# Softmax inverse sums: 32×32 block transpose on the vector engine and row-contiguous stores to the DRAM staging buffer

A Trainium2 kernel in raw Bass, reviewed for correctness before it was run.

## The reference

~~~python
import numpy as np
import jax
import jax.numpy as jnp
def _softmax(x, axis=-1):
    return jax.nn.softmax(x, axis=axis)
def _gelu(x):
    return jax.nn.gelu(x, approximate=True)
def _silu(x):
    return jax.nn.silu(x)
def _sigmoid(x):
    return jax.nn.sigmoid(x)
def _layernorm(x, axis=-1, eps=1e-05):
    m = jnp.mean(x, axis=axis, keepdims=True)
    v = jnp.var(x, axis=axis, keepdims=True)
    return (x - m) / jnp.sqrt(v + eps)
def _scatter_add(tgt, idx, src, axis=0):
    return tgt.at[idx].add(src)
def _segment_sum(src, seg, n):
    return jax.ops.segment_sum(src, seg, n)
kernel_name = 'mk_xattn_ffn_d1_seqx_r2_6e24f9'
def setup_inputs(seed: int=0):
    np.random.seed(seed)
    _w = jnp.asarray
    def _rec_inputs():
        import jax
        import jax.numpy as jnp
        _rk = jax.random.key(seed)
        x = 7.22e-05 + 1 * jax.random.normal(jax.random.fold_in(_rk, 1), (16, 512, 1024), jnp.float32)
        _lenS = 512 - jax.random.randint(jax.random.fold_in(_rk, 7), (16,), 0, max(1, 512 // 4) + 1, jnp.int32)
        _lenS2 = 512 - jax.random.randint(jax.random.fold_in(_rk, 8), (16,), 0, max(1, 512 // 4) + 1, jnp.int32)
        _ctx_512P = jax.random.normal(jax.random.fold_in(_rk, 11), (16, 16, 256), jnp.float32)
        _ctx_512c = jax.random.dirichlet(jax.random.fold_in(_rk, 511), 0.3 * jnp.ones((16,), jnp.float32), (16, 512))
        _ctx_512t = jnp.einsum('bsk,bkd->bsd', _ctx_512c, _ctx_512P)
        _ctx_512t = _ctx_512t * jax.lax.rsqrt(jnp.mean(jnp.square(_ctx_512t)) + 1e-12) * 0.953939
        ctx_512 = -0.000514642 + 1.00011 * (_ctx_512t + 0.3 * jax.random.normal(jax.random.fold_in(_rk, 611), (16, 512, 256), jnp.float32))
        return (x, ctx_512)
    x, ctx_512 = _rec_inputs()
    def _L0_xattn_setup():
        import jax, jax.numpy as jnp
        import numpy as np
        import math
        D_MODEL = 1024
        N_HEADS = 16
        N_GROUPS = 4
        HEADS_PER_GROUP = N_HEADS // N_GROUPS
        HEAD_DIM = D_MODEL // N_HEADS
        B, S = (2, 1024)
        key = jax.random.key(seed)
        k1, k2, k3, k4, k5 = jax.random.split(key, 5)
        q = jax.random.normal(k1, (B, S, D_MODEL), dtype=jnp.float32)
        k = jax.random.normal(k2, (B, S, N_GROUPS * HEAD_DIM), dtype=jnp.float32)
        v = jax.random.normal(k3, (B, S, N_GROUPS * HEAD_DIM), dtype=jnp.float32)
        lim = 1.0 / math.sqrt(D_MODEL)
        Wc = jax.random.uniform(k4, (D_MODEL, D_MODEL), minval=-lim, maxval=lim, dtype=jnp.float32)
        bc = jax.random.uniform(k5, (D_MODEL,), minval=-lim, maxval=lim, dtype=jnp.float32)
        return {'q': q, 'k': k, 'v': v, 'Wc': Wc, 'bc': bc}
    _L0_xattn_all = _L0_xattn_setup()
    _L0_xattn_in = {k: v for k, v in _L0_xattn_all.items() if k in ('Wc', 'bc')}
    del _L0_xattn_all
    def _L0_ffn_setup():
        import jax, jax.numpy as jnp
        import numpy as np
        TOP_K = 8
        NUM_EXPERTS = 32
        key = jax.random.key(seed)
        k1, k2, k3, k4, k5 = jax.random.split(key, 5)
        B, S, D, M, E = (4, 512, 1024, 384, NUM_EXPERTS)
        return {'hidden_states': jax.random.normal(k1, (B, S, D), dtype=jnp.float32), 'gate_kernel': jax.random.normal(k2, (D, E), dtype=jnp.float32) * 0.02, 'gate_proj': jax.random.normal(k3, (E, D, M), dtype=jnp.float32) * 0.02, 'up_proj': jax.random.normal(k4, (E, D, M), dtype=jnp.float32) * 0.02, 'down_proj': jax.random.normal(k5, (E, M, D), dtype=jnp.float32) * 0.02}
    _L0_ffn_all = _L0_ffn_setup()
    _L0_ffn_in = {k: v for k, v in _L0_ffn_all.items() if k in ('gate_kernel', 'gate_proj', 'up_proj', 'down_proj')}
    del _L0_ffn_all
    return {'x': x, 'ctx_512': ctx_512, 'L0_xattn_Wc': _L0_xattn_in['Wc'], 'L0_xattn_bc': _L0_xattn_in['bc'], 'L0_ffn_gate_kernel': _L0_ffn_in['gate_kernel'], 'L0_ffn_gate_proj': _L0_ffn_in['gate_proj'], 'L0_ffn_up_proj': _L0_ffn_in['up_proj'], 'L0_ffn_down_proj': _L0_ffn_in['down_proj']}
def reference(x, ctx_512, L0_xattn_Wc, L0_xattn_bc, L0_ffn_gate_kernel, L0_ffn_gate_proj, L0_ffn_up_proj, L0_ffn_down_proj):
    import jax
    import jax.numpy as jnp
    def _L0_xattn_ref(q, k, v, Wc, bc):
        import jax, jax.numpy as jnp
        import numpy as np
        import math
        D_MODEL = 1024
        N_HEADS = 16
        N_GROUPS = 4
        HEADS_PER_GROUP = N_HEADS // N_GROUPS
        HEAD_DIM = D_MODEL // N_HEADS
        B, S = (2, 1024)
        b, s, _ = q.shape
        qh = q.reshape(b, s, N_GROUPS, HEADS_PER_GROUP, HEAD_DIM).transpose(0, 2, 3, 1, 4)
        kh = k.reshape(b, s, N_GROUPS, HEAD_DIM).transpose(0, 2, 1, 3)
        vh = v.reshape(b, s, N_GROUPS, HEAD_DIM).transpose(0, 2, 1, 3)
        scale = 1.0 / math.sqrt(HEAD_DIM)
        scores = jnp.einsum('bghsd,bgtd->bghst', qh, kh) * scale
        probs = jax.nn.softmax(scores, axis=-1)
        out = jnp.einsum('bghst,bgtd->bghsd', probs, vh)
        out = out.transpose(0, 3, 1, 2, 4).reshape(b, s, D_MODEL)
        return out @ Wc.T + bc
    def _L0_ffn_ref(hidden_states, gate_kernel, gate_proj, up_proj, down_proj):
        import jax, jax.numpy as jnp
        import numpy as np
        TOP_K = 8
        NUM_EXPERTS = 32
        B, S, D = hidden_states.shape
        T = B * S
        x2d = hidden_states.reshape(T, D)
        router_logits = x2d @ gate_kernel
        routing_weights = jax.nn.softmax(router_logits, axis=-1)
        routing_weights, selected_experts = jax.lax.top_k(routing_weights, TOP_K)
        routing_weights = routing_weights / jnp.sum(routing_weights, axis=-1, keepdims=True)
        flat_experts = selected_experts.reshape(-1)
        sort_idx = jnp.argsort(flat_experts)
        token_rows = sort_idx // TOP_K
        sorted_inputs = jnp.take(x2d, token_rows, axis=0)
        group_sizes = jnp.bincount(flat_experts, length=NUM_EXPERTS).astype(jnp.int32)
        w0 = jax.lax.ragged_dot(sorted_inputs, gate_proj, group_sizes, preferred_element_type=jnp.float32)
        w1 = jax.lax.ragged_dot(sorted_inputs, up_proj, group_sizes, preferred_element_type=jnp.float32)
        inter = jax.nn.silu(w0) * w1
        expert_out = jax.lax.ragged_dot(inter, down_proj, group_sizes, preferred_element_type=jnp.float32)
        unsorted = jnp.take(expert_out, jnp.argsort(sort_idx), axis=0)
        per_token = unsorted.reshape(T, TOP_K, D)
        output = jnp.einsum('BKE,BK->BE', per_token.astype(jnp.float32), routing_weights.astype(jnp.float32))
        return output.reshape(B, S, D)
    x = x + _L0_xattn_ref(_layernorm(x, axis=-1), ctx_512, ctx_512, L0_xattn_Wc, L0_xattn_bc)
    x = x + _L0_ffn_ref(_layernorm(x, axis=-1), L0_ffn_gate_kernel, L0_ffn_gate_proj, L0_ffn_up_proj, L0_ffn_down_proj)
    return x
_drawn_inputs = setup_inputs
def setup_inputs(seed=0):
    import zlib
    import numpy as np
    out = dict(_drawn_inputs(seed))
    spreads = {}
    factors = {'L0_xattn_bc': 3.327}
    for name, (base, spread) in spreads.items():
        noise = np.random.default_rng([zlib.crc32(name.encode()), seed]).standard_normal(out[name].shape)
        drawn = base * np.exp(spread * noise) if base else spread * noise
        out[name] = jnp.asarray(drawn.astype(out[name].dtype))
    for name, factor in factors.items():
        out[name] = (out[name] * factor).astype(out[name].dtype)
    return out
~~~

## The kernel before

This version passed the check below.

Parts that the change does not touch are left out, as marked.

~~~python
import concourse.bass as bass
from concourse import mybir
from contextlib import ExitStack
F32 = mybir.dt.float32
F32R = mybir.dt.float32r
BF16 = mybir.dt.bfloat16
I32 = mybir.dt.int32
U32 = mybir.dt.uint32
ALU = mybir.AluOpType
ACT = mybir.ActivationFunctionType
AX = mybir.AxisListType
P = 128
EPS = 1e-5
TOP_K = 8
HEAD_DIM = 64
GROUP_HEADS = 4
SLOT_ROWS = 512
SHORT, HALF_TILE = 384, 256
DMA_RING = 8192
def wait(eng, sem, value):
    if isinstance(value, int) and value <= 0:
        return
    eng.wait_ge(sem, value)
class Chain:
    def __init__(self, eng, sem, before):
        self.eng, self.sem, self.before, self.n = eng, sem, before, 0
    def then(self, instruction):
        instruction.then_inc(self.sem, 1)
        self.n += 1
        self.eng.wait_ge(self.sem, self.before + self.n)
def moe_block(nc, x, ctx_in, Wc, bc, gate_w, gate_proj, up_proj, down_proj, out):
    B, S, D = x.shape
    CD = ctx_in.shape[2]
    E, _, M = gate_proj.shape
    T = B * S
    DC = D // P
    MC = M // P
    TC = ctx_in.shape[1] // P
    SC = S // P
    H = D // HEAD_DIM
    G = H // GROUP_HEADS
    HALF = 512
    NH = D // HALF
    TILES = T // P
    PAD_ROW = T
    TABLE_PAD = E * T
    TABLE_ROWS = TABLE_PAD + SLOT_ROWS
    QUARTERS = SLOT_ROWS // P
    MOST_TILES = (T * TOP_K + E * (SLOT_ROWS - 1)) // SLOT_ROWS
    LEAST_TILES = (T * TOP_K + SLOT_ROWS - 1) // SLOT_ROWS
    SCHED_COLS = (MOST_TILES + 2 + P - 1) // P
    SCHED = SCHED_COLS * P
    assert CD == G * HEAD_DIM and TC * P == 512 and S == 512 and QUARTERS == 4
    x_rows = x.rearrange("b s d -> (b s) d")
    ctx_v = ctx_in.rearrange("b (c p) d -> p b c d", p=P)
    down_v = down_proj.rearrange("e (c p) d -> e p c d", p=P)
    inv_dram = nc.dram_tensor("inverse_sums", (2, GROUP_HEADS, P), F32, kind="Internal").ap()
    xn_dram = nc.dram_tensor("xn_rows", (T + SLOT_ROWS, D), F32, kind="Internal").ap()
    table = nc.dram_tensor("slot_table", (TABLE_ROWS, 2), I32, kind="Internal").ap()
    sched_dram = nc.dram_tensor("tile_schedule", (SCHED, 4), I32, kind="Internal").ap()
    top = ExitStack()
    with top:
        def sb(ctx, name, shape, dt):
            return ctx.enter_context(nc.sbuf_tensor(name, shape, dt))
        def sem(name):
            return top.enter_context(nc.semaphore(name))
        banks = [top.enter_context(nc.psum_tensor(f"bank{n}", [P, 512], F32)) for n in range(8)]
        ident = sb(top, "ident", [P, P], F32)
        slot_base = sb(top, "slot_base", [P, E], F32)
        expert_base = sb(top, "expert_base", [P, E], F32)
        attention_mem = ExitStack()
        with attention_mem:
            WcT_hi = sb(attention_mem, "WcT_hi", [P, DC, D], F32R)
            WcT_lo = sb(attention_mem, "WcT_lo", [P, DC, D], F32R)
            ident_r = sb(attention_mem, "ident_r", [P, P], F32R)
            before_bf = sb(attention_mem, "before_bf", [P, P], BF16)
            ones_bf = sb(attention_mem, "ones_bf", [P, P], BF16)
            gate_sb = sb(attention_mem, "gate_sb", [P, DC, E], F32)
            bias_row = sb(attention_mem, "bias_row", [P, D], F32)
            iota_e = sb(attention_mem, "iota_e", [P, E], F32)
            token_id = sb(attention_mem, "token_id", [P, 1], F32)
            setup_stage(nc, sb, sem, banks, Wc, bc, gate_w, xn_dram, table, out, ident, ident_r, before_bf,
                        ones_bf, gate_sb, bias_row, iota_e, token_id, slot_base, expert_base, WcT_hi, WcT_lo,
                        D=D, DC=DC, E=E, T=T, TABLE_ROWS=TABLE_ROWS)
            x_t = [sb(attention_mem, f"x_t{n}", [P, D], F32) for n in range(SC)]
            xn = sb(attention_mem, "xn", [P, D], F32)
            xq = sb(attention_mem, "xq", [P, H, 2, HEAD_DIM], F32R)
            qT = [sb(attention_mem, f"qT{n}", [P, H, P], F32R) for n in range(2)]
            ctx_sb = sb(attention_mem, "ctx_sb", [P, TC, CD], F32)
            v = sb(attention_mem, "v", [P, TC, G, 2, HEAD_DIM], F32R)
            kT = sb(attention_mem, "kT", [P, G, 512], F32R)
            kT_swapped = sb(attention_mem, "kT_swapped", [P, G, 512], F32R)
            probs = [sb(attention_mem, f"probs{n}", [P, 512], F32) for n in range(4)]
            pT_hi = [sb(attention_mem, f"pT_hi{n}", [P, TC, GROUP_HEADS, P], F32R) for n in range(2)]
            pT_lo = [sb(attention_mem, f"pT_lo{n}", [P, TC, GROUP_HEADS, P], F32R) for n in range(2)]
            oT_hi = sb(attention_mem, "oT_hi", [P, DC, P], F32R)
            oT_lo = sb(attention_mem, "oT_lo", [P, DC, P], F32R)
            o_low = sb(attention_mem, "o_low", [HEAD_DIM, 512], F32)
            o_sum = sb(attention_mem, "o_sum", [P, 2, P], F32)
            o_norm = sb(attention_mem, "o_norm", [P, 2, P], F32)
            inv_wide = [sb(attention_mem, f"inv_wide{n}", [P, 2, P], F32) for n in range(2)]
            x2 = sb(attention_mem, "x2", [P, D], F32)
            xn2 = sb(attention_mem, "xn2", [P, D], F32)
            xn2T = sb(attention_mem, "xn2T", [P, DC, P], F32)
            neg_max = sb(attention_mem, "neg_max", [P, H], F32)
            row_sum = sb(attention_mem, "row_sum", [P, H], F32)
            row_inv = sb(attention_mem, "row_inv", [P, H], F32)
            bn1 = sb(attention_mem, "bn1", [P, 2, 6], F32)
            mv1 = sb(attention_mem, "mv1", [P, 2], F32)
            ln1 = sb(attention_mem, "ln1", [P, 8], F32)
            bn2 = sb(attention_mem, "bn2", [P, 2, 6], F32)
            mv2 = sb(attention_mem, "mv2", [P, 2], F32)
            ln2 = sb(attention_mem, "ln2", [P, 8], F32)
            VAR, ROOT, ERR, ROOT2, SCALE, SHIFT = range(6)
            NEWTON_STEPS = 3
            FACTOR_STEPS = 2 + 2 * NEWTON_STEPS
            ROOT_SEED = float(0x5f3759df)
            logits = sb(attention_mem, "logits", [P, E], F32)
            top_v = sb(attention_mem, "top_v", [P, TOP_K], F32)
            top_i = sb(attention_mem, "top_i", [P, TOP_K], U32)
            top_f = sb(attention_mem, "top_f", [P, TOP_K], F32)
            neg_top = sb(attention_mem, "neg_top", [P, 1], F32)
            top_e = sb(attention_mem, "top_e", [P, TOP_K], F32)
            top_s = sb(attention_mem, "top_s", [P, 1], F32)
            top_inv = sb(attention_mem, "top_inv", [P, 1], F32)
            hot = sb(attention_mem, "hot", [P, TOP_K, E], F32)
            hot_pos = sb(attention_mem, "hot_pos", [P, TOP_K, E], F32)
            chosen = sb(attention_mem, "chosen", [P, E], BF16)
            pos = sb(attention_mem, "pos", [P, E], F32)
            slot_i = sb(attention_mem, "slot_i", [P, TOP_K], I32)
            entry = sb(attention_mem, "entry", [P, TOP_K, 2], I32)
            S_BANK, PT_BANK, O_BANK, MISC = banks[0:2], banks[2:4], banks[4:6], banks[6:8]
            x_in = [sem(f"x_in{s}") for s in range(SC)]
            ctx_loaded = sem("ctx_loaded")
            x2_stored = sem("x2_stored")
            xn2_stored = sem("xn2_stored")
            table_written = sem("table_written")
            ln1_chain, stats1, pool1_chain, ln1_ready = sem("ln1_chain"), sem("stats1"), sem("pool1_chain"), sem("ln1_ready")
            xn_ready, xq_hi_ready, xq_ready, xbias_ready = sem("xn_ready"), sem("xq_hi_ready"), sem("xq_ready"), sem("xbias_ready")
            qt_done, qt_copied = sem("qt_done"), sem("qt_copied")
            vhi_ready, vlo_ready, kt_done = sem("vhi_ready"), sem("vlo_ready"), sem("kt_done")
            kt_copied, kts_copied = sem("kt_copied"), sem("kts_copied")
            scores_done, max_ready, exp_ready = sem("scores_done"), sem("max_ready"), sem("exp_ready")
            inverse_stored, inverse_wide, onorm_ready = sem("inverse_stored"), sem("inverse_wide"), sem("onorm_ready")
            inverse_ready = sem("inverse_ready")
            pt_done, pthi_copied, ptlo_copied = sem("pt_done"), sem("pthi_copied"), sem("ptlo_copied")
            pv_done, olow_copied, osum_ready = sem("pv_done"), sem("olow_copied"), sem("osum_ready")
            othi_ready, otlo_ready = sem("othi_ready"), sem("otlo_ready")
            wo_done, x2_ready, back_chain, stats2 = sem("wo_done"), sem("x2_ready"), sem("back_chain"), sem("stats2")
            ln2_chain = sem("ln2_chain")
            pool2_chain, ln2_ready, xn2_ready = sem("pool2_chain"), sem("ln2_ready"), sem("xn2_ready")
            xt2_done, xt2_copied, router_done, logits_copied = sem("xt2_done"), sem("xt2_copied"), sem("router_done"), sem("logits_copied")
            top_ready, topexp_ready, chosen_ready, rank_done = sem("top_ready"), sem("topexp_ready"), sem("chosen_ready"), sem("rank_done")
            rank_copied, entry_ready = sem("rank_copied"), sem("entry_ready")
            fence = {n: sem(f"fence_{n}") for n in ("dve", "pool", "sp")}
            BACK_STEPS = 12
            AHEAD = 3
            INVERT = {4 * g + 2: g for g in range(G)}
            OUT_SUM = {0: (1, 2), 4: (1, 3), 8: (0, 0), 12: (0, 1)}
            OUT_SPLIT = {h + 1: back_group for h, back_group in OUT_SUM.items()}
            PROJECT = {1: ((0, 0, 2),), 2: ((0, 2, 4),), 3: ((0, 4, 6),), 4: ((1, 0, 2),), 5: ((1, 2, 5),),
                       6: ((0, 6, 8),), 7: ((1, 5, 8),)}
            NEXT_STATS, NEXT_NORM, NEXT_SPLIT, NEXT_QUERIES = (1, 2), 5, 6, (9, 10, 11, 12)
            RESIDUAL, STATS2, NORM2, TRANSPOSE2, ROUTER = (7, 8), (8, 9), 12, (13, 14), 15
            CHOOSE, RANKS, PLACE = (0, 1), 3, (3, 5)
            SCATTERS = {8: (0,), 11: (1,), 12: (2,), 13: (3, 4), 14: (5, 6), 15: (7,)}
            FIRST_TILE_VALUES, FIRST_TILE_KEYS = {0: 2, 4: 3}, {2: 2, 6: 3}
            LAST_TILE_VALUES, LAST_TILE_KEYS = {8: 0, 12: 1}, {10: 0, 14: 1}
            class Tile:
                def __init__(self, b, s):
                    self.b, self.s, self.i = b, s, b * SC + s
                    known = isinstance(b, int)
                    self.back1 = not (known and self.i < 1)
                    self.back2 = not (known and self.i < 2)
                    self.next = not (known and self.i == TILES - 1)
                    if s < SC - 1:
                        self.next_b, self.next_s = b, s + 1
                    else:
                        self.next_b, self.next_s = b + 1, 0
            def all_tiles(eng, tile):
                for s in range(SC):
                    tile(Tile(0, s))
                with eng.Fori(1, B - 1) as b:
                    for s in range(SC):
                        tile(Tile(b, s))
                for s in range(SC):
                    tile(Tile(B - 1, s))
            def values_and_keys_at(t, h):
                due = []
                if t.s == 0:
                    due += [(t.b, plan[h], plan is FIRST_TILE_VALUES) for plan in (FIRST_TILE_VALUES, FIRST_TILE_KEYS) if h in plan]
                if t.s == SC - 1 and t.next:
                    due += [(t.b + 1, plan[h], plan is LAST_TILE_VALUES) for plan in (LAST_TILE_VALUES, LAST_TILE_KEYS) if h in plan]
                return due
            block = attention_mem.enter_context(nc.Block())
            @block.sync
            def _(sp):
                def store(j):
                    sp.wait_ge(x2_ready, 2 * j + 2)
                    sp.dma_start(out[bass.ds(j * P, P), :], x2[:, :]).then_inc(x2_stored, 16)
                    sp.wait_ge(xn2_ready, j + 1)
                    sp.dma_start(xn_dram[bass.ds(j * P, P), :], xn2[:, :]).then_inc(xn2_stored, 16)
                def load_ctx(b):
                    wait(sp, vlo_ready, G * b)
                    sp.dma_start(ctx_sb[:, :, :], ctx_v[:, bass.ds(b, 1), :, :].rearrange("p b c d -> p (b c) d")
                                 ).then_inc(ctx_loaded, 16)
                def load_x(i, s):
                    wait(sp, x2_ready, 2 * (i - SC) + 2)
                    sp.dma_start(x_t[s][:, :], x_rows[bass.ds(i * P, P), :]).then_inc(x_in[s], 16)
                def hold(semaphore, value):
                    sp.wait_ge(semaphore, value)
                    sp.sem_inc(fence["sp"], 1)
                def widen_inverse(i, g):
                    n = G * i + g
                    heads = slice(GROUP_HEADS * g, GROUP_HEADS * (g + 1))
                    hold(inverse_ready, n + 1)
                    wait(sp, inverse_wide, 32 * (n - 1))
                    with nc.allow_non_contiguous_dma(reason="512 numbers"):
                        sp.dma_start(inv_dram[g % 2].rearrange("h q -> q h"), row_inv[:, heads]).then_inc(inverse_stored, 16)
                    hold(inverse_stored, 16 * n + 16)
                    wait(sp, onorm_ready, n - 1)
                    for r in range(2):
                        sp.dma_start(inv_wide[g % 2][HEAD_DIM * r:HEAD_DIM * (r + 1), :, :],
                                     inv_dram[g % 2].rearrange("(a two) q -> two a q", two=2)[r:r + 1, :, :].to_broadcast([HEAD_DIM, 2, P])
                                     ).then_inc(inverse_wide, 16)
                def tile(t):
                    if not (isinstance(t.i, int) and t.i >= TILES - 2):
                        load_x(t.i + 2, (t.s + 2) % SC)
                    if t.back2:
                        store(t.i - 2)
                    if t.s == 2 and not (isinstance(t.b, int) and t.b == B - 1):
                        load_ctx(t.b + 1)
                    for g in range(G):
                        widen_inverse(t.i, g)
                for n in range(2):
                    load_x(n, n)
                load_ctx(0)
                all_tiles(sp, tile)
                store(TILES - 2)
                store(TILES - 1)
                sp.wait_ge(x2_stored, 16 * TILES)
                sp.wait_ge(xn2_stored, 16 * TILES)
            @block.gpsimd
            def _(pool):
                def hold(semaphore, value):
                    if isinstance(value, int) and value <= 0:
                        return
                    pool.wait_ge(semaphore, value)
                    pool.sem_inc(fence["pool"], 1)
                def factors(f, mv, scale, chain, before, signal):
                    def column(n):
                        return f[:, n:n + 1]
                    count = before
                    def step(instruction):
                        nonlocal count
                        instruction.then_inc(chain, 1)
                        count += 1
                        hold(chain, count)
                    step(pool.tensor_scalar(column(VAR), mv[:, 1:2], EPS, None, ALU.add))
                    step(pool.tensor_scalar(column(ROOT).bitcast(I32), column(VAR).bitcast(I32), -0.5, ROOT_SEED, ALU.mult, ALU.add))
# ... lines 261 to 267 left out
                def factors1(i):
                    hold(stats1, i + 1)
                    hold(xn_ready, i)
                    factors(ln1, mv1, HEAD_DIM ** -0.5, pool1_chain, FACTOR_STEPS * i, ln1_ready)
                def queries_lo(i, s):
                    hold(xq_hi_ready, i + 1)
                    pool.tensor_tensor(xq[:, :, 1, :], xn[:, :].rearrange("p (h d) -> p h d", d=HEAD_DIM),
                                       xq[:, :, 0, :].bitcast(F32), ALU.subtract).then_inc(xq_ready, 1)
                    pool.tensor_tensor(x_t[s][:, :], x_t[s][:, :], bias_row[:, :], ALU.add).then_inc(xbias_ready, 1)
                def factors2(j):
                    hold(stats2, j + 1)
                    hold(xn2_ready, j)
                    factors(ln2, mv2, 1.0, pool2_chain, FACTOR_STEPS * j, ln2_ready)
                def normalise_out(i, g):
                    n = G * i + g
                    hold(osum_ready, 2 * n + 2)
                    hold(inverse_wide, 32 * n + 32)
                    hold(otlo_ready, n)
                    pool.tensor_tensor(o_norm[:, :, :], o_sum[:, :, :], inv_wide[g % 2][:, :, :], ALU.mult
                                       ).then_inc(onorm_ready, 1)
                def scatter(j, ks):
                    if ks[0] == 0:
                        hold(entry_ready, j + 1)
                    for k in ks:
                        pool.indirect_dma_start(
# ... lines 293 to 317 left out
            def _(act):
# ... lines 319 to 340 left out
                def exponent(i, h):
                    act.wait_ge(max_ready, H * i + h + 1)
                    wait(act, pt_done, H * i + h - 3)
                    if h % GROUP_HEADS == 0:
                        wait(act, inverse_ready, G * (i - 1) + h // GROUP_HEADS + 1)
                    act.activation(probs[h % 4][:, :], S_BANK[h % 2][:, :], ACT.Exp, bias=neg_max[:, h:h + 1],
                                   accum_out=row_sum[:, h:h + 1]).then_inc(exp_ready, 1)
                def copy_probs_hi(i, h):
                    g, k = divmod(h, GROUP_HEADS)
                    act.wait_ge(pt_done, H * i + h + 1)
                    if k == 0:
# ... lines 352 to 424 left out
                normalise2(TILES - 1)
                for n in range(2):
                    copy_xn2(TILES - 1, n)
                top_exponent(TILES - 1)
            @block.vector
            def _(dve):
                def statistics(n, sum_chain, before, bn, mv, rows, signal):
                    dve.bn_stats(bn[:, n, :], rows[:, n * HALF:(n + 1) * HALF]).then_inc(sum_chain, 1)
                    if n == 1:
                        dve.wait_ge(sum_chain, before + 2)
                        dve.sem_inc(fence["dve"], 1)
                        dve.bn_aggr(mv[:, :], bn[:, :, :]).then_inc(signal, 1)
                def statistics1(i, s, n):
                    if n == 0:
                        dve.wait_ge(x_in[s], (i - s) * (16 // SC) + 16)
                        wait(dve, ln1_ready, 2 * i)
                    statistics(n, ln1_chain, 2 * i, bn1, mv1, x_t[s], stats1)
                def values_lo(b, g):
                    dve.wait_ge(vhi_ready, G * b + g + 1)
                    dve.tensor_tensor(v[:, :, g, 1, :], ctx_sb[:, :, g * HEAD_DIM:(g + 1) * HEAD_DIM],
                                      v[:, :, g, 0, :].bitcast(F32), ALU.subtract).then_inc(vlo_ready, 1)
                def copy_keys_swapped(b, g):
                    dve.wait_ge(kt_copied, G * b + g + 1)
                    for to, at in ((0, HEAD_DIM), (HEAD_DIM, 0)):
                        dve.tensor_copy(kT_swapped[to:to + HEAD_DIM, g, :], O_BANK[g % 2][at:at + HEAD_DIM, :]
                                        ).then_inc(kts_copied, 1)
                def maximum(i, h):
                    dve.wait_ge(scores_done, H * i + h + 1)
                    dve.tensor_reduce(neg_max[:, h:h + 1], S_BANK[h % 2][:, :], AX.X, ALU.max, negate=True
                                      ).then_inc(max_ready, 1)
                def invert(i, g):
                    heads = slice(GROUP_HEADS * g, GROUP_HEADS * (g + 1))
                    dve.wait_ge(exp_ready, H * i + GROUP_HEADS * (g + 1))
                    wait(dve, inverse_stored, 16 * (G * (i - 1) + g + 1))
                    dve.reciprocal(row_inv[:, heads], row_sum[:, heads]).then_inc(inverse_ready, 1)
                def copy_probs_lo(i, h):
                    g, k = divmod(h, GROUP_HEADS)
                    dve.wait_ge(pthi_copied, H * i + h + 1)
                    dve.tensor_tensor(pT_lo[g % 2][:, :, k, :], PT_BANK[h % 2][:, :].rearrange("p (c t) -> p c t", c=TC),
                                      pT_hi[g % 2][:, :, k, :].bitcast(F32), ALU.subtract).then_inc(ptlo_copied, 1)
                def sum_out(i, g):
                    dve.wait_ge(olow_copied, G * i + g + 1)
                    wait(dve, onorm_ready, G * i + g)
                    for r in range(2):
                        hi, low = (o.rearrange("p (a two t) -> p a two t", two=2, t=P)[:, :, r, :]
                                   for o in (O_BANK[g % 2][0:HEAD_DIM, :], o_low[:, :]))
                        dve.tensor_tensor(o_sum[HEAD_DIM * r:HEAD_DIM * (r + 1), :, :], hi, low, ALU.add).then_inc(osum_ready, 1)
                def split_out_lo(i, g):
                    dve.wait_ge(othi_ready, G * i + g + 1)
                    dve.tensor_tensor(oT_lo[:, 2 * g:2 * g + 2, :], o_norm[:, :, :], oT_hi[:, 2 * g:2 * g + 2, :].bitcast(F32),
                                      ALU.subtract).then_inc(otlo_ready, 1)
                def residual(j, n, s):
                    cols = slice(n * HALF, (n + 1) * HALF)
                    dve.wait_ge(wo_done, NH * j + n + 1)
                    if n == 0:
                        dve.wait_ge(xbias_ready, j + 1)
                        wait(dve, x2_stored, 16 * j)
                        wait(dve, xn2_ready, j)
                    dve.tensor_tensor(x2[:, cols], MISC[n][:, :], x_t[s][:, cols], ALU.add).then_inc(x2_ready, 1)
                def statistics2(j, n):
                    if n == 0:
                        wait(dve, ln2_ready, 2 * j)
                    dve.wait_ge(x2_ready, 2 * j + n + 1)
                    statistics(n, ln2_chain, 2 * j, bn2, mv2, x2, stats2)
                def copy_logits(j):
                    dve.wait_ge(router_done, j + 1)
                    dve.tensor_copy(logits[:, :], MISC[0][:, 0:E]).then_inc(logits_copied, 1)
                def choose(j):
                    chain = Chain(dve, back_chain, BACK_STEPS * j)
# ... lines 494 to 500 left out
                def mark(j):
                    chain = Chain(dve, back_chain, BACK_STEPS * j + 3)
                    chain.then(dve.tensor_tensor(hot[:, :, :], top_f[:, :].unsqueeze(2).to_broadcast([P, TOP_K, E]),
                                                 iota_e[:, :].unsqueeze(1).to_broadcast([P, TOP_K, E]), ALU.is_equal))
                    with nc.allow_low_precision(reason="a sum of one 1 at most"):
                        dve.tensor_reduce(chosen[:, :], hot[:, :, :].rearrange("p k e -> p e k"), AX.X, ALU.add
                                          ).then_inc(chosen_ready, 1)
                    assert chain.n == 1
                def place(j):
# ... lines 510 to 516 left out
                    wait(dve, table_written, 16 * TOP_K * j)
                    with nc.allow_low_precision(reason="one whole number below 2 ** 24 and zeros, summed in float32"):
                        chain.then(dve.tensor_reduce(slot_i[:, :], hot_pos[:, :, :], AX.X, ALU.add))
                    assert chain.n == 4
# ... lines 521 to 533 left out
                            copy_logits(i - 2)
                        if h + AHEAD < H:
                            maximum(i, h + AHEAD)
                        elif t.next:
                            maximum(i + 1, h + AHEAD - H)
                        if h in INVERT:
                            invert(i, INVERT[h])
                        if t.back2:
                            if h == CHOOSE[0]:
                                choose(i - 2)
                            if h == CHOOSE[1]:
                                mark(i - 2)
                        copy_probs_lo(i, h)
                        if h in OUT_SUM and (t.back1 or not OUT_SUM[h][0]):
                            sum_out(i - OUT_SUM[h][0], OUT_SUM[h][1])
                        if h in OUT_SPLIT and (t.back1 or not OUT_SPLIT[h][0]):
                            split_out_lo(i - OUT_SPLIT[h][0], OUT_SPLIT[h][1])
                        for b, g, is_values in values_and_keys_at(t, h):
                            if is_values:
                                values_lo(b, g)
                            else:
                                copy_keys_swapped(b, g)
                        if t.back2:
                            if h == PLACE[0]:
                                place(i - 2)
                            if h == PLACE[1]:
                                enter(i - 2)
                        if h in NEXT_STATS and t.next:
                            statistics1(i + 1, t.next_s, NEXT_STATS.index(h))
                        if t.back1 and h in RESIDUAL:
                            residual(i - 1, RESIDUAL.index(h), (t.s - 1) % SC)
                        if t.back1 and h in STATS2:
                            statistics2(i - 1, STATS2.index(h))
                for n in range(2):
                    statistics1(0, 0, n)
                values_lo(0, 0)
                values_lo(0, 1)
                copy_keys_swapped(0, 0)
                copy_keys_swapped(0, 1)
                for h in range(AHEAD):
                    maximum(0, h)
                all_tiles(dve, tile)
                for step in (copy_logits, choose, mark, place, enter):
                    step(TILES - 2)
                for g in (G - 2, G - 1):
                    sum_out(TILES - 1, g)
                    split_out_lo(TILES - 1, g)
                for n in range(2):
                    residual(TILES - 1, n, SC - 1)
                for n in range(2):
                    statistics2(TILES - 1, n)
                for step in (copy_logits, choose, mark, place, enter):
                    step(TILES - 1)
            @block.tensor
            def _(pe):
                def transpose_queries(i, n):
                    pe.wait_ge(xq_ready, i + 1)
                    if n >= 2:
                        pe.wait_ge(qt_copied, 4 * i + n - 1)
                    elif isinstance(i, int) and i == 1:
                        pe.wait_ge(qt_copied, n + 3)
                    else:
                        wait(pe, x2_ready, 2 * (i - 2) + n + 1)
                    for k in range(4):
                        last = nc.tensor.transpose(MISC[n % 2][:, k * P:(k + 1) * P].bitcast(F32R),
                                                   xq[:, 4 * n + k, :, :].rearrange("p two d -> p (two d)"), ident_r[:, :])
                    last.then_inc(qt_done, 1)
# ... lines 601 to 607 left out
                def scores(b, s, i, h):
                    g = h // GROUP_HEADS
                    if h % 4 == 0:
                        pe.wait_ge(qt_copied, 4 * i + h // 4 + 1)
# ... lines 612 to 625 left out
                def values(b, s, i, g, cs):
                    if cs[0] == 0:
                        pe.wait_ge(ptlo_copied, H * i + GROUP_HEADS * (g + 1))
                        wait(pe, osum_ready, 2 * (G * i + g - 1))
                        keys = None
# ... lines 631 to 720 left out
        schedule_stage(nc, sb, sem, slot_base, expert_base, sched_dram, sched_row, tiles_over, T=T, E=E,
                       SCHED_COLS=SCHED_COLS, TABLE_PAD=TABLE_PAD, LEAST_TILES=LEAST_TILES)
        experts_stage(nc, sb, sem, banks, sched_row, tiles_over, xn_dram, table, gate_proj, up_proj, down_v, out,
                      T=T, D=D, DC=DC, M=M, MC=MC, E=E, TABLE_PAD=TABLE_PAD, MOST_TILES=MOST_TILES, LEAST_TILES=LEAST_TILES)
def setup_stage(nc, sb, sem, banks, Wc, bc, gate_w, xn_dram, table, out, ident, ident_r, before_bf, ones_bf, gate_sb,
                bias_row, iota_e, token_id, slot_base, expert_base, WcT_hi, WcT_lo, *, D, DC, E, T, TABLE_ROWS):
    ROWS = TABLE_ROWS // P
    assert ROWS * P == TABLE_ROWS and T % SLOT_ROWS == 0
    mem = ExitStack()
    with mem:
# ... lines 731 to 740 left out
        GROUPS = [(c, n) for c in range(DC) for n in range(DC // 4)]
# ... lines 742 to 801 left out
def schedule_stage(nc, sb, sem, slot_base, expert_base, sched_dram, sched_row, tiles_over, *, T, E, SCHED_COLS, TABLE_PAD,
                   LEAST_TILES):
    SIZES = T // SLOT_ROWS
    mem = ExitStack()
    with mem:
        steps = sb(mem, "steps", [P, SIZES], F32)
        upto = sb(mem, "upto", [P, E, E], F32)
# ... lines 809 to 887 left out
def experts_stage(nc, sb, sem, banks, sched_row, tiles_over, xn_dram, table, gate_proj, up_proj, down_v, out, *,
                  T, D, DC, M, MC, E, TABLE_PAD, MOST_TILES, LEAST_TILES):
    Q = SLOT_ROWS // P
    NH = D // 512
    OUT_GROUPS = Q * NH
    QUAD = 32
    KQ = P // QUAD
    RUNS = SLOT_ROWS // QUAD
    QUARTER_ROW = D // KQ
# ... lines 897 to 900 left out
    with mem:
# ... lines 902 to 921 left out
        GU_BANK = banks[0:6]
        D_BANK = (banks[6:8], banks[0:2], banks[2:4], banks[6:8])
        ROWS_AFTER = (0, 2, 5)
# ... lines 925 to 934 left out
        def tiles_from(eng, first, used, tile):
            with eng.Fori(first, MOST_TILES) as t:
                with eng.If(t < used):
                    tile(t)
        block = mem.enter_context(nc.Block())
        @block.sync
        def _(sp):
            def hold(semaphore, value):
                sp.wait_ge(semaphore, value)
                sp.sem_inc(fence["sp"], 1)
# ... lines 945 to 969 left out
            def tile(t):
                load_gate_up(t - 1)
                load_entries(t)
                load_down(t - 1)
                hold(d_loaded, 16 * t)
            used = used_tiles(sp)
            load_entries(0)
# ... lines 977 to 981 left out
            load_down(used - 1)
            hold(d_loaded, 16 * used)
        @block.gpsimd
        def _(pool):
            def hold(semaphore, value):
                if isinstance(value, int) and value <= 0:
                    return
                pool.wait_ge(semaphore, value)
                pool.sem_inc(fence["pool"], 1)
            def gather(t):
                hold(entry_loaded, 16 * KQ * (t + 1))
                pool.tensor_scalar(gather_row[:, :], entry_in[:, :, 0], float(KQ), quarter_no[:, :], ALU.mult, ALU.add
                                   ).then_inc(rows_made, 1)
                hold(rows_made, t + 1)
                hold(xt_ready, DC * t)
                for m in range(RUNS):
                    pool.indirect_dma_start(
# ... lines 999 to 1001 left out
            def keep(t):
                pool.tensor_copy(entry_next[:, :, :], entry_in[:, :, :]).then_inc(entry_taken, 1)
                hold(entry_taken, t + 1)
            def take(t):
                hold(scattered, 16 * Q * t)
                for k in range(KQ):
                    quad = slice(k * QUAD, (k + 1) * QUAD)
                    pool.tensor_copy(entry_now[quad, :, :],
                                     entry_next[quad, :, :].rearrange("r (q k) two -> r q k two", k=KQ)[:, :, k, :]
                                     ).then_inc(entry_kept, 1)
                hold(entry_kept, KQ * (t + 1))
            def scatter(t):
                for q in range(Q):
                    hold(left_ready, Q * t + q + 1)
                    hold(right_ready, Q * t + q + 1)
                    pool.indirect_dma_start(
                        out=out, out_offset=bass.IndirectOffsetOnAxis(ap=entry_now[:, q, 0:1], axis=0),
                        in_=rows_out[:, q, :], in_offset=None, bounds_check=T + SLOT_ROWS - 1, oob_is_err=True,
                        compute_op=ALU.add).then_inc(scattered, 16)
            def tile(t):
                hold(gathered, 16 * RUNS * t)
                take(t - 2)
                keep(t - 1)
# ... lines 1025 to 1031 left out
            keep(0)
            hold(gathered, 16 * RUNS)
            gather(1)
            tile(2)
            tiles_from(pool, 3, used, tile)
            hold(gathered, 16 * RUNS * used)
            take(used - 2)
            keep(used - 1)
            scatter(used - 2)
            take(used - 1)
            scatter(used - 1)
            hold(scattered, 16 * Q * used)
        @block.scalar
        def _(act):
# ... lines 1046 to 1049 left out
            def gate_up_hi(t, j):
                cols = slice(j * P, (j + 1) * P)
                act.wait_ge(gu_loaded, 16 * 2 * KQ * (t + 1))
                wait(act, gu_done, MC * (t - 1) + j + 1)
# ... lines 1054 to 1099 left out
        def _(dve):
# ... lines 1101 to 1110 left out
            def gate_up_lo(t, j):
                cols = slice(j * P, (j + 1) * P)
                dve.wait_ge(guhi_ready, MC * t + j + 1)
                dve.tensor_tensor(gu_lo[:, :, :, cols], gu_raw[:, :, :, cols].rearrange("p n c m -> p c n m"),
# ... lines 1115 to 1169 left out
        def _(pe):
# ... lines 1171 to 1223 left out
            def tile(t):
                size = pe.value_load(sched_row[0:1, bass.ds(4 * t + 3, 1)], min_val=0, max_val=2)
                with pe.If(size > 1):
                    products(t, HALF_TILE)
                with pe.Else():
                    with pe.If(size > 0):
                        products(t, SHORT)
                    with pe.Else():
                        products(t, SLOT_ROWS)
            used = used_tiles(pe)
# ... lines 1234 to 1236 left out
_INS = ["x", "ctx_512", "L0_xattn_Wc", "L0_xattn_bc", "L0_ffn_gate_kernel", "L0_ffn_gate_proj", "L0_ffn_up_proj",
        "L0_ffn_down_proj"]
def kernel(**inputs):
# ... lines 1240 to 1245 left out
    for name in _INS:
        a = _np.ascontiguousarray(inputs[name])
        arrays[f"in_{name}"] = a
        args.append(nc.dram_tensor(f"in_{name}", a.shape, _mybir.dt.from_np(a.dtype), kind="ExternalInput").ap())
    B, S, D = inputs["x"].shape
    out = nc.dram_tensor("out_rows", (B * S + SLOT_ROWS, D), F32, kind="ExternalOutput").ap()
# ... lines 1252 to 1255 left out
~~~

## The change

The inverse softmax sums of each head group go through a small DRAM buffer so that they can be broadcast across the partitions of `inv_wide`. Before, they were stored straight from a `[P, 4]` column slice, which moves 512 single numbers. Now the vector engine turns the padded `[P, 32]` tile `row_inv` in 32×32 blocks into a double-buffered `inv_turned`. Four small DMAs then store runs of 32 contiguous numbers per head, with the semaphore counts and the buffer-reuse wait adapted.

~~~diff
--- before.py
+++ after.py
@@ -45,8 +45,9 @@
     PAD_ROW = T
     TABLE_PAD = E * T
     TABLE_ROWS = TABLE_PAD + SLOT_ROWS
     QUARTERS = SLOT_ROWS // P
+    BLOCK = 32
     MOST_TILES = (T * TOP_K + E * (SLOT_ROWS - 1)) // SLOT_ROWS
     LEAST_TILES = (T * TOP_K + SLOT_ROWS - 1) // SLOT_ROWS
     SCHED_COLS = (MOST_TILES + 2 + P - 1) // P
     SCHED = SCHED_COLS * P
@@ -103,9 +104,10 @@
             xn2 = sb(attention_mem, "xn2", [P, D], F32)
             xn2T = sb(attention_mem, "xn2T", [P, DC, P], F32)
             neg_max = sb(attention_mem, "neg_max", [P, H], F32)
             row_sum = sb(attention_mem, "row_sum", [P, H], F32)
-            row_inv = sb(attention_mem, "row_inv", [P, H], F32)
+            row_inv = sb(attention_mem, "row_inv", [P, BLOCK], F32)
+            inv_turned = [sb(attention_mem, f"inv_turned{n}", [P, BLOCK], F32) for n in range(2)]
             bn1 = sb(attention_mem, "bn1", [P, 2, 6], F32)
             mv1 = sb(attention_mem, "mv1", [P, 2], F32)
             ln1 = sb(attention_mem, "ln1", [P, 8], F32)
             bn2 = sb(attention_mem, "bn2", [P, 2, 6], F32)
@@ -140,8 +142,9 @@
             qt_done, qt_copied = sem("qt_done"), sem("qt_copied")
             vhi_ready, vlo_ready, kt_done = sem("vhi_ready"), sem("vlo_ready"), sem("kt_done")
             kt_copied, kts_copied = sem("kt_copied"), sem("kts_copied")
             scores_done, max_ready, exp_ready = sem("scores_done"), sem("max_ready"), sem("exp_ready")
+            inverse_turned = sem("inverse_turned")
             inverse_stored, inverse_wide, onorm_ready = sem("inverse_stored"), sem("inverse_wide"), sem("onorm_ready")
             inverse_ready = sem("inverse_ready")
             pt_done, pthi_copied, ptlo_copied = sem("pt_done"), sem("pthi_copied"), sem("ptlo_copied")
             pv_done, olow_copied, osum_ready = sem("pv_done"), sem("olow_copied"), sem("osum_ready")
@@ -211,14 +214,15 @@
                     sp.wait_ge(semaphore, value)
                     sp.sem_inc(fence["sp"], 1)
                 def widen_inverse(i, g):
                     n = G * i + g
-                    heads = slice(GROUP_HEADS * g, GROUP_HEADS * (g + 1))
-                    hold(inverse_ready, n + 1)
+                    hold(inverse_turned, n + 1)
                     wait(sp, inverse_wide, 32 * (n - 1))
-                    with nc.allow_non_contiguous_dma(reason="512 numbers"):
-                        sp.dma_start(inv_dram[g % 2].rearrange("h q -> q h"), row_inv[:, heads]).then_inc(inverse_stored, 16)
-                    hold(inverse_stored, 16 * n + 16)
+                    for k in range(P // BLOCK):
+                        heads = slice(BLOCK * k + GROUP_HEADS * g, BLOCK * k + GROUP_HEADS * (g + 1))
+                        sp.dma_start(inv_dram[g % 2, :, BLOCK * k:BLOCK * (k + 1)], inv_turned[g % 2][heads, :]
+                                     ).then_inc(inverse_stored, 16)
+                    hold(inverse_stored, 64 * n + 64)
                     wait(sp, onorm_ready, n - 1)
                     for r in range(2):
                         sp.dma_start(inv_wide[g % 2][HEAD_DIM * r:HEAD_DIM * (r + 1), :, :],
                                      inv_dram[g % 2].rearrange("(a two) q -> two a q", two=2)[r:r + 1, :, :].to_broadcast([HEAD_DIM, 2, P])
@@ -454,10 +458,12 @@
                                       ).then_inc(max_ready, 1)
                 def invert(i, g):
                     heads = slice(GROUP_HEADS * g, GROUP_HEADS * (g + 1))
                     dve.wait_ge(exp_ready, H * i + GROUP_HEADS * (g + 1))
-                    wait(dve, inverse_stored, 16 * (G * (i - 1) + g + 1))
                     dve.reciprocal(row_inv[:, heads], row_sum[:, heads]).then_inc(inverse_ready, 1)
+                    dve.wait_ge(inverse_ready, G * i + g + 1)
+                    wait(dve, inverse_stored, 64 * (G * i + g - 1))
+                    dve.transpose(inv_turned[g % 2][:, :], row_inv[:, :]).then_inc(inverse_turned, 1)
                 def copy_probs_lo(i, h):
                     g, k = divmod(h, GROUP_HEADS)
                     dve.wait_ge(pthi_copied, H * i + h + 1)
                     dve.tensor_tensor(pT_lo[g % 2][:, :, k, :], PT_BANK[h % 2][:, :].rearrange("p (c t) -> p c t", c=TC),
@@ -563,8 +569,9 @@
                         if t.back1 and h in RESIDUAL:
                             residual(i - 1, RESIDUAL.index(h), (t.s - 1) % SC)
                         if t.back1 and h in STATS2:
                             statistics2(i - 1, STATS2.index(h))
+                dve.memset(row_inv[:, :], 0.0)
                 for n in range(2):
                     statistics1(0, 0, n)
                 values_lo(0, 0)
                 values_lo(0, 1)
~~~

## The check

The check is the build for the chip, then a run in the instruction-level simulator with its race detector on. The run must end, and the outputs must be finite and agree with the reference within bounds. The ways it can end:

A. it passes
B. a data race: two accesses to the same memory (SBUF, PSUM or DRAM) that nothing orders, a PSUM bank conflict among them
C. a semaphore race: a wait that different increments can meet, or an increment or clear that is not ordered with a wait and can change what the wait sees
D. deadlock or hang: instructions wait on each other for ever, whether the build finds the cycle, the simulator stops, or the run times out
E. NaN or inf turns up in an output or on the way
F. wrong values: finite, but they differ from the reference by more than the check allows
G. a read of memory that was never written or still holds another tile's data, or an access out of bounds
H. the build refuses the kernel: no space, an operand or instruction that the hardware rules do not allow, or a check of the builder such as low-precision accumulation
I. the chip stops the program with an error

## The review, before the run

**Layout.** The block transpose gives `inv_turned[32k+c, j] = row_inv[32k+j, c]`. The DMA takes rows `BLOCK*k + 4g .. +4` into `inv_dram[g % 2, :, 32k:32k+32]`. Head h at query 32k+j therefore lands at `[h, 32k+j]`, as before. Both sides are `[4, 32]` with a contiguous last dim. The transpose moves F32 to F32, both dims are multiples of 32, and input and output start at partition 0.

**Uninitialised reads.** The transpose reads all 32 columns, while reciprocals fill only 0–15, four at a time. `dve.memset(row_inv[:, :], 0.0)` opens the DVE stream and covers the rest.

**Ordering on `row_inv` (least trusted).**
- Reciprocal to transpose is a same-engine read-after-write. `dve.wait_ge(inverse_ready, G * i + g + 1)` closes it.
- The memset carries no increment. Later DVE instructions do, and DVE waits on them, first on `sum_chain` in `statistics1(0, 0, 1)`. In-order completion puts the memset before every reciprocal and transpose. PE already relies on such cumulative order with `last.then_inc(qt_done, 1)`.
- Transpose n reads columns that reciprocal n+1 writes, and DVE never waits on `inverse_turned`. Reciprocal n+1 waits for `exp_ready` of head 4g+7. That exponent waits for `max_ready` of `maximum(i, 4g+7)`, issued in slot 4g+4, after transpose n in slot 4g+2. Across tiles, `maximum(i+1, 3)` is issued in slot 0, after slot 14. The order is closed.

**`inv_turned`.** Transpose n overwrites the buffer of group n-2. `wait(dve, inverse_stored, 64 * (G * i + g - 1))` requires groups 0..n-2 to be stored in full. Values for n = 0 and 1 are -64 and 0, which `wait` skips. SP reads it after `hold(inverse_turned, n + 1)`.

**Counts on `inverse_stored`.** Four DMAs × 16 = 64 per group. SP holds at 64n+64 before broadcasting. Group n-1's stores are issued only after SP has seen 64(n-1), so they cannot fill in for group n-2 in the DVE wait. The final value is 64·256 = 16384; `gathered` already goes above 32768.

**`inv_dram`.** The wait on `inverse_wide`, 32(n-1), still precedes all four stores in SP's stream. The four destinations are disjoint. The broadcasts follow the full hold.

**`row_sum`.** ACT still waits on `inverse_ready`, which the reciprocal still increments.

**Deadlock.** The reuse wait tightens from group n-4 to n-2.
- Slot 2, g=0, needs store (i-1,2). SP must have passed the broadcasts of (i-1,1), which need (i-2,3) normalised. DVE already required that at `sum_out(i-1, 0)` in slot 8 of tile i-1.
- Slot 6 needs store (i-1,3), hence (i-1,0) normalised. `sum_out(i-1, 1)` in slot 12 already required it.
- Slot 10 needs store (i,0). SP passes the broadcasts of (i-1,3), needing (i-1,1) normalised, which `sum_out(i-1, 2)` in slot 0 required. It also passes `load_x(i+2)` and `store(i-2)`, which need the residual, statistics and norm of tile i-2, all work of tile i-1.
- Slot 14 needs store (i,1), hence (i-1,2) normalised, required at slot 4.

No wait depends on later DVE work.

**Space.** The listed attention tensors plus `top` come to about 217,000 bytes per partition. 224 KiB less the 8 KiB that `DMA_RING` suggests is 221,184. The change adds 320 bytes and one semaphore.

**Numerics.** The same reciprocals are moved unchanged; unused columns are never stored.

**Remaining doubt.** The race detector might want an explicit semaphore for the memset, or the builder might reject this form of the vector transpose. The skill's VectorE page describes independently transposed 32×32 blocks written to SBUF, which is the use here.

A 78%, B 9%, C 2%, D 3%, E 1%, F 2%, G 1%, H 4%, I 0%

Forecast: A.

## The result

The version failed with a semaphore race.

~~~text
SemaphoreRace: Pool (I-1218) waits for semaphore $138 inverse_wide >= 32, which can be met by SP (I-273) (incremented it to 16), SP (I-274) (incremented it to 32) and also by SP (I-283) (incremented it to 48), SP (I-284) (incremented it to 64): on hardware the wait may pass after either.
~~~

## The repair

A later version passed the same check. Against the failing version:

~~~diff
--- before.py
+++ after.py
@@ -210,19 +210,19 @@
                 def load_x(i, s):
                     wait(sp, x2_ready, 2 * (i - SC) + 2)
                     sp.dma_start(x_t[s][:, :], x_rows[bass.ds(i * P, P), :]).then_inc(x_in[s], 16)
                 def hold(semaphore, value):
                     sp.wait_ge(semaphore, value)
                     sp.sem_inc(fence["sp"], 1)
                 def widen_inverse(i, g):
                     n = G * i + g
                     hold(inverse_turned, n + 1)
-                    wait(sp, inverse_wide, 32 * (n - 1))
+                    wait(sp, inverse_wide, 32 * n)
                     for k in range(P // BLOCK):
                         heads = slice(BLOCK * k + GROUP_HEADS * g, BLOCK * k + GROUP_HEADS * (g + 1))
                         sp.dma_start(inv_dram[g % 2, :, BLOCK * k:BLOCK * (k + 1)], inv_turned[g % 2][heads, :]
                                      ).then_inc(inverse_stored, 16)
                     hold(inverse_stored, 64 * n + 64)
                     wait(sp, onorm_ready, n - 1)
                     for r in range(2):
                         sp.dma_start(inv_wide[g % 2][HEAD_DIM * r:HEAD_DIM * (r + 1), :, :],
                                      inv_dram[g % 2].rearrange("(a two) q -> two a q", two=2)[r:r + 1, :, :].to_broadcast([HEAD_DIM, 2, P])
~~~

## Why

**Which increments collide.** All four named increments come from the broadcast loop in `widen_inverse`. The tool gives their running totals as 16, 32, 48 and 64. Each group adds 2 × 16 = 32, so I-273 and I-274 are group n = 0, and I-283 and I-284 are group n = 1.

The numbering agrees. For n = 1 the code after I-274 emits:
- `hold(inverse_turned, n + 1)`: two instructions (275, 276).
- `wait(sp, inverse_wide, 32 * (n - 1))`: value 0, nothing emitted.
- Four stores (277–280).
- `hold(inverse_stored, 64 * n + 64)`: two instructions (281, 282).
- `wait(sp, onorm_ready, n - 1)`: value 0, nothing emitted.
- The two broadcasts, 283 and 284.

The waiter is Pool's `hold(inverse_wide, 32 * n + 32)` in `normalise_out`, with n = 0.

**What is missing.** Nothing SP waits on before I-283 says that group 0's broadcasts have landed on every engine. `inverse_turned` 2 comes from `invert(0, 1)` in slot 6. `sum_out(0, 0)`, which Pool needs before it normalises group 0, comes in slot 8, so no path runs through Pool. In general `32 * (n - 1)` covers groups 0..n-2 at most. Four broadcasts can be in flight on the semaphore together, and a total of 32 can be a mixture.

**Why the version before passed.** It had the same `32 * (n - 1)` and the same Pool wait. The store between the broadcasts differed. It was one DMA of `[128, 4]`; it is now four of `[4, 32]`.

The Trainium skill's page "DMA: Bandwidth & Descriptors" says that a DMA runs on the largest k ≤ 16 dividing the slowest dims of both sides. It adds that each engine's semaphore increment lands only after that engine's earlier writes, and that on the sync queue the sequencer itself writes the other 16 − k at once.

The old store has k = 16, as do the 64-partition broadcasts before it on the same queue. `hold(inverse_stored, 16 * n + 16)` therefore also proved that group n-1's broadcasts had finished on all 16 engines. The new stores have k = 4, always on the lowest-numbered engines. The full 64 proves nothing about the other twelve. The rewrite removed an ordering that no line spelled out.

**The repair.** One line changes: `wait(sp, inverse_wide, 32 * n)`. When SP reaches it, the broadcasts of exactly n groups have been issued, so 32n is the full total and no later increment exists to stand in. Group n+1's broadcasts cannot be issued before 32(n+1), which is the value Pool awaits for group n. This cures the race and does not merely silence the check.

It also makes SP's own wait unambiguous; at n = 2 the old form waited for 32 with 64 already issued. It adds no cycle, since SP waits only for its own earlier DMAs. The price is that group n's stores no longer overlap group n-1's broadcasts.

The transpose, `inv_turned`, the memset and the new counts on `inverse_stored` stay as they were and have no part in the fault.

**Not settled.** The message does not say how the checker orders DMAs of one queue. That the old store's sixteen engines are why the earlier version passed is an inference from its pass, SP's code and the skill. Keeping k = 4 stores and placing the wait directly before the broadcasts should also serve (not run).

## On a chip

Yes, it could do harm: eight fast engines giving four increments each reach 32 while the other eight have landed nothing of group 0, and Pool would then multiply by unwritten or stale parts of `inv_wide[0]`. The Trainium skill's page "DMA: Bandwidth & Descriptors" reports stale partitions on trn2 from this pattern, two DMAs in flight on one semaphore. How often it would strike here is not shown; Pool also waits for `osum_ready`, which may give the broadcasts time to land but does not order them.

## The review in hindsight

The review chose A and gave C 2%. The step that went wrong is "The wait on `inverse_wide`, 32(n-1), still precedes all four stores in SP's stream." It checked that wait only as a guard for reuse of `inv_dram` and carried it over as unchanged. It never counted `inverse_wide` against Pool's `hold(inverse_wide, 32 * n + 32)`.

For `inverse_stored` it asked the right question, whether group n-1's increments could fill in for group n-2. Asked of `inverse_wide` at n = 1, the answer was in the code. The wait value is 0 and emits nothing, `wait(sp, onorm_ready, n - 1)` is also 0, and group 0's and group 1's broadcasts can be in flight together while Pool waits for 32.

That alone would also have condemned the version that passed, so a second step was needed: what had ordered them before? The review noted that "Both sides are `[4, 32]`" for layout only. Reading the slowest dim as an engine count, 128 giving 16 and 4 giving 4, would have shown that the hold on the store no longer covered the earlier broadcasts.

Its suspicion of the memset was a false trail; the repaired version passes with it unchanged.

## What to carry to other kernels

When a DMA's shape changes, recompute how many DMA engines it uses. A completion wait on a sixteen-engine DMA may have been covering earlier DMAs of that queue as well, which on the sync or scalar queue a wait on a four-engine DMA can do for at most four engines; check that each earlier DMA has a wait of its own. For every semaphore shared by successive DMAs, count the most that can be issued while the awaited increments have not all landed; if that exceeds the awaited value, a partial mixture may satisfy the wait. Do this for semaphores the change leaves alone too, since the order they relied on may have come from the lines that were replaced.
